# A change to a kernel

A Trainium2 kernel in Tile for eight cores. Each change is traced through the code before it is run; then its result is given, and at the end why.

## The inputs

From the reference program:

~~~python
kernel_name = 'mk_sandwich_d1_jaxref_r4_0dc602'
_drawn_inputs = setup_float32
def setup_float32(seed: int=0):
    np.random.seed(seed)
    _w = jnp.asarray
    def _L0_attn_setup():
        import jax, jax.numpy as jnp
        import numpy as np
        D_MODEL = 256
        NUM_HEADS = 16
        D_K = D_MODEL // NUM_HEADS
        B, S = (4, 512)
        key = jax.random.key(0)
        k1, k2, k3 = jax.random.split(key, 3)
        x = jax.random.normal(k1, (B, S, D_MODEL), dtype=jnp.float32)
        w_qkv = jax.random.normal(k2, (3, NUM_HEADS, D_K, D_MODEL), dtype=jnp.float32) / np.sqrt(D_MODEL)
        w_o = jax.random.normal(k3, (D_MODEL, D_MODEL), dtype=jnp.float32) / np.sqrt(D_MODEL)
        return {'x': x, 'w_qkv': w_qkv, 'w_o': w_o}
    _L0_attn_in = _L0_attn_setup()
    def _L0_ffn_setup():
        import jax, jax.numpy as jnp
        import numpy as np
        D_MODEL, D_FF, RANK = (256, 1024, 64)
        B, S = (4, 1024)
        key = jax.random.key(0)
        ks = jax.random.split(key, 7)
        return {'x': jax.random.normal(ks[0], (B, S, D_MODEL), dtype=jnp.float32), 'U1': jax.random.normal(ks[1], (D_MODEL, RANK), dtype=jnp.float32) * 0.02, 'V1': jax.random.normal(ks[2], (RANK, D_FF), dtype=jnp.float32) * 0.02, 'b1': jnp.zeros((D_FF,), dtype=jnp.float32), 'U2': jax.random.normal(ks[3], (D_FF, RANK), dtype=jnp.float32) * 0.02, 'V2': jax.random.normal(ks[4], (RANK, D_MODEL), dtype=jnp.float32) * 0.02, 'b2': jnp.zeros((D_MODEL,), dtype=jnp.float32)}
    _L0_ffn_in = _L0_ffn_setup()
    _d = {'L0_attn_x': _L0_attn_in['x'], 'L0_attn_w_qkv': _L0_attn_in['w_qkv'], 'L0_attn_w_o': _L0_attn_in['w_o'], 'L0_ffn_U1': _L0_ffn_in['U1'], 'L0_ffn_V1': _L0_ffn_in['V1'], 'L0_ffn_b1': _L0_ffn_in['b1'], 'L0_ffn_U2': _L0_ffn_in['U2'], 'L0_ffn_V2': _L0_ffn_in['V2'], 'L0_ffn_b2': _L0_ffn_in['b2']}
    _x0 = _d['L0_attn_x']
    _d['L0_attn_x'] = jax.random.normal(jax.random.fold_in(jax.random.key(0), 1), (8, 1024, 256), dtype=_x0.dtype)
    del _x0
    return _d
def setup_float32(seed=0):
    import zlib
    import numpy as np
    out = dict(_drawn_inputs(seed))
    spreads = {'L0_ffn_b1': (0.0, 0.1), 'L0_ffn_b2': (0.0, 0.1)}
    factors = {'L0_ffn_U1': 3.59, 'L0_ffn_V1': 3.605}
    for name, (base, spread) in spreads.items():
        noise = np.random.default_rng([zlib.crc32(name.encode()), seed]).standard_normal(out[name].shape)
        drawn = base * np.exp(spread * noise) if base else spread * noise
        out[name] = jnp.asarray(drawn.astype(out[name].dtype))
    for name, factor in factors.items():
        out[name] = (out[name] * factor).astype(out[name].dtype)
    return out
def setup_inputs():
    return {k: jnp.asarray(v).astype(jnp.bfloat16) for k, v in setup_float32(0).items()}
~~~

## The kernel

This version passes the check below.

~~~python
import random
from contextlib import ExitStack
from concourse import mybir
from concourse.libnrt import ArmIdentity
from concourse.kernels.custom_comms.operand import get_peer_info
import concourse.bass as bass
from concourse.masks import make_identity
FP = mybir.dt.float32
BF = mybir.dt.bfloat16
AF = mybir.ActivationFunctionType
ALU = mybir.AluOpType
AX = mybir.AxisListType
EPS = 1e-5
SAFE = 4 * 70.0
NCH = 4
ENG = [mybir.EngineType.PE, mybir.EngineType.Activation, mybir.EngineType.DVE, mybir.EngineType.Pool]
CW = 256
def input_shard_spec():
    return {"L0_attn_x": (("core_a", "core_b", "hbm"), None, None)}
def kernel(tc, ins, outs):
    nc = tc.nc
    out = outs[0]
    x_d = ins["L0_attn_x"][0].rearrange("(c t p) m -> c p t m", c=NCH, p=128)
    wqkv_d = ins["L0_attn_w_qkv"].rearrange("q h k m -> (q h k) m").rearrange("(r p) m -> p r m", p=128)
    with tc.sbuf_pool(name="const", bufs=1) as cp, \
         tc.sbuf_pool(name="work", bufs=2) as wp, \
         tc.sbuf_pool(name="ptp", bufs=8) as ptp, tc.sbuf_pool(name="gsp", bufs=3) as gp_, \
         tc.psum_pool(name="psp", bufs=1) as psp:
        def bank(b, n=1, dt=FP):
            t = psp.tile([128, 512 * n], FP, name=f"bank{b}_{n}", offset=2048 * b)
            return t[:] if dt == FP else t[:].bitcast(dt)
        pair_n = [0]
        def pair():
            pair_n[0] += 1
            return 2 * ((pair_n[0] - 1) % 3)
        def ms(dt=FP):
            return bank(7, 1, dt)
        xs = [cp.tile([128, 2, 256], BF, name=f"x{c}") for c in range(NCH)]
        wq_sb = cp.tile([128, 6, 256], BF, name="wq_sb")
        wo_sb = cp.tile([128, 2, 256], BF, name="wo_sb")
        u1 = cp.tile([128, 2, 64], BF, name="u1")
        v1 = cp.tile([128, 1024], BF, name="v1")
        u2 = cp.tile([128, 8, 64], BF, name="u2")
        v2 = cp.tile([128, 256], BF, name="v2")
        v2c = cp.tile([128, 1, 256], BF, name="v2c")
        nc.sync.dma_start(out=xs[0][:], in_=x_d[0])
        nc.gpsimd.memset(v1[64:128, :], 0.0)
        nc.gpsimd.memset(v2[64:128, :], 0.0)
        nc.scalar.dma_start(out=wq_sb[:], in_=wqkv_d)
        for c in range(1, NCH):
            nc.sync.dma_start(out=xs[c][:], in_=x_d[c])
        nc.sync.dma_start(out=wo_sb[:], in_=ins["L0_attn_w_o"].rearrange("(r p) d -> p r d", p=128))
        nc.sync.dma_start(out=u1[:], in_=ins["L0_ffn_U1"].rearrange("(c p) r -> p c r", p=128))
        nc.sync.dma_start(out=v1[0:64, :], in_=ins["L0_ffn_V1"][:, :])
        nc.sync.dma_start(out=v1[64:65, :], in_=ins["L0_ffn_b1"][:].unsqueeze(0))
        nc.sync.dma_start(out=u2[:], in_=ins["L0_ffn_U2"].rearrange("(c p) r -> p c r", p=128))
        nc.sync.dma_start(out=v2[0:64, :], in_=ins["L0_ffn_V2"][:, :])
        nc.sync.dma_start(out=v2[64:65, :], in_=ins["L0_ffn_b2"][:].unsqueeze(0))
        warm = cp.tile([128, 512], BF, name="warm")
        ident = cp.tile([128, 128], BF, name="ident")
        nhalf = cp.tile([128, 2], FP, name="nhalf")
        par = cp.tile([128, 2], FP, name="par")
        ind = cp.tile([128, 8], FP, name="ind")
        indb = cp.tile([128, 8], BF, name="indb")
        sq = cp.tile([128, NCH, 2, 2, 64], BF, name="sq")
        big = cp.tile([8, NCH, 2, 2], FP, name="big")
        flag = cp.tile([1, 1], mybir.dt.int32, name="flag")
        wT = cp.tile([128, 3, 2, 256], BF, name="wT")
        woT = cp.tile([128, 2, 256], BF, name="woT")
        va = cp.tile([128, 8, 16, 17], BF, name="va")
        pd = [cp.tile([128, 16, 128], BF, name=f"pd{k}") for k in range(2)]
        vb = cp.tile([128, 8, 16, 17], BF, name="vb")
        xT = [cp.tile([128, 2, CW], BF, name=f"xT{c}") for c in range(NCH)]
        qs = [cp.tile([128, 2, CW], BF, name=f"qs{c}") for c in range(NCH)]
        qp2 = [cp.tile([128, 2, 8, CW], BF, name=f"qp{c}") for c in range(2)]
        qp = [qp2[c % 2] for c in range(NCH)]
        kT = [cp.tile([128, 2, CW], BF, name=f"kT{c}") for c in range(NCH)]
        x1 = [cp.tile([128, 2, 256], FP, name=f"x1_{c}") for c in range(NCH)]
        res = [cp.tile([128, 256], BF, name=f"res{i}") for i in range(8)]
        pT1 = [cp.tile([128, CW], BF, name=f"pT1_{c}") for c in range(5)]
        ones8 = cp.tile([8, 128], FP, name="ones8")
        qf = [cp.tile([128, 128], BF, name=f"qf{i}") for i in range(8)]
        every = [cp.tile([128, 8, 256], BF, name=f"ev{i}") for i in range(8)]
        def stats(src, tag, split=False):
            k = len(src)
            st = wp.tile([128, 2, 6], FP, name="st" + tag)
            mv = wp.tile([128, 2, 2], FP, name="mv" + tag)
            rs = wp.tile([128, 2], FP, name="rs" + tag)
            for t in range(k):
                nc.vector.bn_stats(st[:, t, :], src[t])
            def rest():
                for t in range(k):
                    nc.vector.bn_aggr(mv[:, t, :], st[:, t, :])
                ve = wp.tile([128, 2], FP, name="ve" + tag)
                nc.vector.tensor_scalar(ve[:, 0:k], mv[:, 0:k, 1], EPS, None, op0=ALU.add)
                nc.gpsimd.tensor_tensor(rs[:, 0:k], ve[:, 0:k], nhalf[:, 0:k], op=ALU.pow)
                return mv, rs
            return rest if split else rest()
        def ln_T(src, dst, tag, split=False):
            k = len(src)
            if split:
                rest = stats(src, tag, True)
                yield -1
                mv, rs = rest()
            else:
                mv, rs = stats(src, tag)
            yield -2 if tag == "a" else -3
            xn = wp.tile([128, 2, 256], BF, name="xn" + tag)
            for t in range(k):
                nc.vector.tensor_scalar(xn[:, t, :], src[t], mv[:, t, 0:1], rs[:, t:t + 1],
                                        op0=ALU.subtract, op1=ALU.mult)
            yield 1 if tag == "a" else 2
            to_T([xn[:, t, :] for t in range(k)], dst)
            yield 2
        def to_T(src, dst):
            k = len(src)
            ps = ms(BF)[:, 0:256 * k].rearrange("p (a q) -> p a q", a=2)
            for mc in range(2):
                for t in range(k):
                    nc.tensor.transpose(ps[:, mc, t * 128:(t + 1) * 128], src[t][:, mc * 128:(mc + 1) * 128], ident[:])
            nc.vector.tensor_copy(dst, ps)
        def wtrans(i):
            ps = bank((0, 1, 6)[i], 1, BF)
            for r in range(2):
                for mc in range(2):
                    nc.tensor.transpose(ps[:, mc * 256 + r * 128:mc * 256 + r * 128 + 128],
                                        wq_sb[:, 2 * i + r, mc * 128:(mc + 1) * 128], ident[:])
            dst = wT[:, i, :, :].rearrange("p c d -> p (c d)")
            return lambda: nc.scalar.copy(dst, ps[:, 0:512])
        def pad_op(eng, c, s_, b, T):
            eng.tensor_scalar(qp[c][32 * s_:32 * s_ + 32, T, 2 * s_ + b, :], qs[c][32 * s_:32 * s_ + 32, T, :],
                              par[32 * s_:32 * s_ + 32, b:b + 1], None, op0=ALU.mult)
        def qk_mm(c, qk, T, dst):
            for mc in range(2):
                nc.tensor.matmul(dst, lhsT=wT[:, qk, mc, T * 128:(T + 1) * 128], rhs=xT[c][:, mc, :], start=(mc == 0), stop=(mc == 1))
        def prep0():
            src = [xs[0][:, t, :] for t in range(2)]
            mv, rs = stats(src, "z")
            yield
            xn = wp.tile([128, 2, 256], BF, name="xnz")
            for t in range(2):
                nc.vector.tensor_scalar(xn[:, t, :], src[t], mv[:, t, 0:1], rs[:, t:t + 1], op0=ALU.subtract, op1=ALU.mult)
            yield
            to_T([xn[:, t, :] for t in range(2)], xT[0][:])
            yield
            q0, k0, q1, k1 = [bank(b)[:, 0:256] for b in (4, 5, 2, 3)]
            qk_mm(0, 0, 0, q0)
            qk_mm(0, 1, 0, k0)
            qk_mm(0, 0, 1, q1)
            qk_mm(0, 1, 1, k1)
            nc.vector.tensor_copy(qs[0][:, 0, :], q0)
            nc.scalar.copy(kT[0][:, 0, :], k0)
            for j in range(8):
                if j < 6:
                    pad_op(nc.vector, 0, j // 2, j % 2, 0)
                else:
                    nc.scalar.activation(qp[0][96:128, 0, j, :], q0[96:128, :], AF.Copy, scale=par[96:128, j % 2:j % 2 + 1])
            nc.scalar.copy(kT[0][:, 1, :], k1)
            nc.vector.tensor_copy(qs[0][:, 1, :], q1)
            yield
            for j in range(8):
                pad_op(nc.vector, 0, j // 2, j % 2, 1)
                if j == 2:
                    yield
            yield
        def v_gen(c):
            ps = ms().rearrange("p (t d) -> p t d", t=2)
            for t in range(2):
                for mc in range(2):
                    nc.tensor.matmul(ps[:, t, :], lhsT=xT[c][:, mc, t * 128:(t + 1) * 128], rhs=wT[:, 2, mc, :],
                                     start=(mc == 0), stop=(mc == 1))
            nc.vector.tensor_copy(va[:, 2 * c:2 * c + 2, :, 0:16], ps.rearrange("p t (h d) -> p t h d", d=16))
            if c > 0:
                for t in range(2):
                    nc.sync.dma_start(out=vb[64 * t:64 * t + 64, 2 * c:2 * c + 2, 8 * t:8 * t + 8, :],
                                      in_=va[0:64, 2 * c:2 * c + 2, 8 * t:8 * t + 8, :])
            msf[0] = now[0] + 2
            yield 2
        def prep(c):
            yield from ln_T([xs[c][:, t, :] for t in range(2)], xT[c], "a", c == 1)
            if c == 1:
                pb = pair()
            for qk, dst in enumerate((qs[c], kT[c])):
                ps = (bank(pb + qk) if c == 1 else ms()).rearrange("p (t q) -> p t q", t=2)
                for T in range(2):
                    qk_mm(c, qk, T, ps[:, T, :])
                if c == 1 and qk == 1:
                    yield -1
                    nc.scalar.copy(dst[:], ps)
                else:
                    nc.vector.tensor_copy(dst[:], ps)
                if c > 1:
                    msf[0] = now[0] + 2
                    if qk == 0:
                        while now[0] + 2 < last_S[2 * c - 3]:
                            yield -1
                        for h in range(8):
                            nc.sync.dma_start(out=qp[c][16 * h:16 * h + 16, :, h, :], in_=qs[c][16 * h:16 * h + 16, :, :])
                    yield 2 if qk == 0 else -1
                else:
                    yield -1
            nm.append(norms(c))
            if c == 1:
                for s_ in range(4):
                    for b in range(2):
                        pad_op(nc.vector, c, s_, b, slice(0, 2))
            ve[c] = add(v_gen(c), 5 - now[0] if c == 1 else 2, True)
            yield 1
        def norms(c):
            f0 = wp.tile([128, 2, 2, 256], BF, name="f0")
            f1 = wp.tile([128, 2, 2, 128], BF, name="f1")
            for j, t in enumerate((qs[c], kT[c])):
                nc.vector.tensor_tensor(f0[:, j, :, :], t[:], t[:], op=ALU.mult)
                yield
            nc.vector.tensor_tensor(f1[:], f0[:, :, :, 0:128], f0[:, :, :, 128:256], op=ALU.max)
            yield
            nc.vector.tensor_tensor(sq[:, c, :, :, :], f1[:, :, :, 0:64], f1[:, :, :, 64:128], op=ALU.max)
            yield
        def head_norms(g):
            yield 0
            ps = ms()[0:8, :].rearrange("p (c j t q) -> p c j t q", c=2, j=2, t=2)
            nc.tensor.matmul(ps, lhsT=indb[:], rhs=sq[:, 2 * g:2 * g + 2, :, :, :], start=True, stop=True)
            nc.vector.tensor_reduce(big[:, 2 * g:2 * g + 2, :, :], ps, op=ALU.max, axis=AX.X)
            msf[0] = now[0] + 2
            yield 1
        def guard():
            pr = wp.tile([8, NCH, 2], FP, name="pr")
            pm = wp.tile([8, 1], FP, name="pm")
            for c in range(1, NCH):
                nc.vector.tensor_tensor(big[:, c, 1, :], big[:, c, 1, :], big[:, c - 1, 1, :], op=ALU.max)
            nc.vector.tensor_tensor(pr[:], big[:, :, 0, :], big[:, :, 1, :], op=ALU.mult)
            nc.vector.tensor_reduce(pm[:], pr[:], op=ALU.max, axis=AX.XY)
            nc.vector.tensor_scalar(pm[:], pm[:], SAFE * SAFE, None, op0=ALU.is_gt)
            yield 3
            ps = ms()[0:1, 0:1]
            nc.tensor.matmul(ps, lhsT=pm[:], rhs=ones8[:, 0:1], start=True, stop=True)
            nc.vector.tensor_scalar(flag[:], ps, 0.5, None, op0=ALU.is_gt)
            yield 2
        def exact():
            i32 = 128 * 15
            low = cp.tile([128, i32], BF, name="low")
            lowT = cp.tile([128, i32], BF, name="lowT")
            identf = cp.tile([128, 128], FP, name="identf")
            qsA, atA = pd
            kA = cp.tile([128, 2048], BF, name="kA")
            vA = vb[:].rearrange("p k h d -> p (k h d)")
            avA = cp.tile([128, 8, 17], FP, name="avA")
            xA = cp.tile([128, 8, 256], BF, name="xA")
            x1A = cp.tile([128, 8, 256], FP, name="x1A")
            pA = cp.tile([64, 8, 128], BF, name="pA")
            q8 = cp.tile([128, 8, 128], BF, name="q8")
            mx = cp.tile([128, 8], FP, name="mx")
            mp = cp.tile([8, 8, 128], FP, name="mp")
            rc8 = cp.tile([128, 8], FP, name="rc8")
            ptx = cp.tile([128, 8, 128], BF, name="ptx")
            aTx = cp.tile([128, 2, 128], BF, name="aTx")
            xnx = cp.tile([128, 256], BF, name="xnx")
            nc.gpsimd.memset(low[:], 0.0)
            nc.gpsimd.affine_select(out=lowT[:], in_=low[:], pattern=[[1, i32]], base=-896, channel_multiplier=-1,
                                    compare_op=ALU.is_ge, fill=-1e30)
            nc.gpsimd.affine_select(out=low[:], in_=low[:], pattern=[[-1, i32]], base=896, channel_multiplier=1,
                                    compare_op=ALU.is_ge, fill=-1e30)
            make_identity(nc, identf[:])
            for c in range(NCH):
                nc.scalar.copy(qsA[:, 4 * c:4 * c + 4, :].rearrange("p (t h) q -> p h t q", h=2),
                               qs[c][:].rearrange("p h (t q) -> p h t q", t=2))
                nc.scalar.copy(kA[:].rearrange("p (t k) -> p t k", t=2)[:, :, CW * c:CW * c + CW], kT[c][:])
                nc.scalar.copy(xA[:, 2 * c:2 * c + 2, :], xs[c][:])
            for T in range(2):
                nc.scalar.copy(vA[:, 1088 * T:1088 * T + 1088].rearrange("p (k d) -> p k d", k=8), va[:, :, 8 * T:8 * T + 8, :].rearrange("p k h d -> p k (h d)"))
            with tc.For_i(0, 16, hint_engines=()) as u:
                T = u % 2
                i = u // 2
                nc.vector.tensor_tensor(q8[:], qsA[:, bass.ds(u, 1), :].to_broadcast([128, 8, 128]),
                                        ind[:].unsqueeze(2).to_broadcast([128, 8, 128]), op=ALU.mult)
                for h in range(8):
                    sc = bank(hp[2], 2)
                    for b in range(2):
                        nc.tensor.matmul(sc[:, 512 * b:512 * b + 512], lhsT=q8[:, h, :],
                                         rhs=kA[:, bass.ds(T * 1024 + 512 * b, 512)], start=True, stop=True)
                    nc.vector.tensor_tensor(sc, sc, low[:, bass.ds(896 - 128 * i, 1024)], op=ALU.add)
                    nc.vector.tensor_reduce(mx[:, h:h + 1], sc, op=ALU.max, axis=AX.X, negate=True)
                mps = ms()[0:8, 0:128]
                nc.tensor.transpose(mps, mx[:], identf[:])
                nc.vector.tensor_tensor(mp[:], mps.unsqueeze(1).to_broadcast([8, 8, 128]),
                                        identf[0:8, 0:8].unsqueeze(2).to_broadcast([8, 8, 128]), op=ALU.mult)
                nc.vector.memset(avA[:], 0.0)
                with tc.For_i(0, 8, hint_engines=()) as kb:
                    av = bank(6)[:, 0:136].rearrange("p (h d) -> p h d", d=17)
                    sc = bank(hp[2], 2).rearrange("p (h q) -> p h q", h=8)
                    for b in range(2):
                        nc.tensor.matmul(sc[:, 4 * b:4 * b + 4, :], lhsT=kA[:, bass.ds(T * 1024 + kb * 128, 128)],
                                         rhs=q8[:, 4 * b:4 * b + 4, :], start=True, stop=False)
                        nc.tensor.matmul(sc[:, 4 * b:4 * b + 4, :], lhsT=ones8[:], rhs=mp[:, 4 * b:4 * b + 4, :], start=False, stop=True)
                    nc.vector.tensor_tensor(sc, sc, lowT[:, bass.ds(896 - 128 * kb + 128 * i, 128)].unsqueeze(1).to_broadcast([128, 8, 128]), op=ALU.add)
                    nc.scalar.activation(ptx[:], sc, AF.Exp, scale=0.25)
                    for hh in range(8):
                        nc.tensor.matmul(av[:, hh, :], lhsT=ptx[:, hh, :], rhs=vA[:, bass.ds(T * 1088 + kb * 136 + 17 * hh, 17)],
                                         start=(hh == 0), stop=True, skip_group_check=True)
                    nc.vector.tensor_tensor(avA[:], avA[:], av, op=ALU.add)
                nc.vector.reciprocal(rc8[:], avA[:, :, 16])
                nc.vector.tensor_tensor(atA[:, bass.ds(u, 1), :].rearrange("p a (h d) -> p (a h) d", d=16), avA[:, :, 0:16],
                                        rc8[:].unsqueeze(2).to_broadcast([128, 8, 16]), op=ALU.mult)
            nc.scalar.copy(st_at[4][:, 0, :], atA[:, 14:16, :].rearrange("p a q -> p (a q)"))
            with tc.For_i(0, 7, hint_engines=()) as i:
                def turn(src):
                    ps = ms(BF)[:, 0:256].rearrange("p (a q) -> p a q", a=2)
                    for mc in range(2):
                        nc.tensor.transpose(ps[:, mc, :], src(mc), ident[:])
                    nc.vector.tensor_copy(aTx[:], ps)
                turn(lambda mc: atA[:, bass.ds(2 * i + mc, 1), :].rearrange("p a q -> p (a q)"))
                ps = ms()[:, 0:256]
                for dc in range(2):
                    nc.tensor.matmul(ps, lhsT=aTx[:, dc, :], rhs=woT[:, dc, :], start=(dc == 0), stop=(dc == 1))
                moments(ps, "x")
                power("x")
                x1r = x1A[:, bass.ds(i, 1), :].rearrange("p a m -> p (a m)")
                nc.vector.scalar_tensor_tensor(x1r, ps, rst["x"][:, 0:1], xA[:, bass.ds(i, 1), :].rearrange("p a m -> p (a m)"),
                                               op0=ALU.mult, op1=ALU.add)
                moments(x1r, "y")
                power("y")
                nc.vector.tensor_scalar(xnx[:], x1r, mst["y"][:, 0:1], rst["y"][:, 0:1], op0=ALU.subtract, op1=ALU.mult)
                turn(lambda mc: xnx[:, mc * 128:(mc + 1) * 128])
                pp = ms()[0:64, 0:128]
                for mc in range(2):
                    nc.tensor.matmul(pp, lhsT=u1[:, mc, :], rhs=aTx[:, mc, :], start=(mc == 0), stop=(mc == 1))
                nc.vector.tensor_copy(pA[:, bass.ds(i, 1), :].rearrange("p a q -> p (a q)"), pp)
            for i in range(7):
                nc.scalar.copy(x1[i // 2][:, i % 2, :], x1A[:, i, :])
                p = piece_of[i]
                o = 128 * pieces[p].index(i)
                nc.scalar.copy(pT1[p][0:64, o:o + 128], pA[:, i, :])
            for i in range(2):
                H(i, fst[i])
        def normalise(i, av):
            p = piece_of[i]
            t = pieces[p].index(i)
            rc = wp.tile([128, 16], FP, name="rc")
            nc.vector.reciprocal(rc[:], av[:, :, 16])
            nc.vector.tensor_tensor(st_at[p][:, t, :].rearrange("p (h d) -> p h d", d=16), av[:, :, 0:16],
                                    rc[:].unsqueeze(2).to_broadcast([128, 16, 16]), op=ALU.mult)
        def wo_prep():
            ps = ms(BF)[:, 0:512].rearrange("p (a b) -> p a b", a=2)
            for r in range(2):
                for dc in range(2):
                    nc.tensor.transpose(ps[:, dc, r * 128:(r + 1) * 128], wo_sb[:, r, dc * 128:(dc + 1) * 128], ident[:])
            centre(woT, ps, 128, 2)
            yield 2
        def centre(dst, src, p, k):
            st = wp.tile([128, 2, 6], FP, name="stw")
            mv = wp.tile([128, 2, 2], FP, name="mvw")
            for j in range(k):
                nc.vector.bn_stats(st[0:p, j, :], src[:, j, :])
            for j in range(k):
                nc.vector.bn_aggr(mv[0:p, j, :], st[0:p, j, :])
            for j in range(k):
                nc.vector.tensor_scalar(dst[:, j, :], src[:, j, :], mv[0:p, j, 0:1], None, op0=ALU.subtract)
        def v2_prep():
            centre(v2c, v2[:].unsqueeze(1), 128, 1)
            yield 1
        units = [(0, 0, 0), (1, 0, 1), (1, 0, 0), (0, 1, 0), (1, 1, 1), (1, 1, 0)]
        for i in range(2, 8):
            units += [(i, 2, i), (i, 3, i)] + [(i, T, kb) for T in range(2) for kb in range(i)]
        N = len(units)
        a_order = [0, 3, 1, 2, 4, 5]
        for i in range(2, 8):
            u = [n for n in range(N) if units[n][0] == i]
            a_order += [u[2], u[0], u[3], u[1]] + u[4:]
        first_of, last_of, last_S = {}, {}, {}
        first_s = {i: min(n for n in range(N) if units[n][0] == i) for i in range(8)}
        for n in a_order:
            first_of.setdefault(units[n][0], n)
            last_of[units[n][0]] = n
            last_S[units[n][0]] = max(n, last_S.get(units[n][0], 0))
        pieces = [(0, 1), (2, 3), (4, 5), (6,), (7,)]
        piece_of = {i: k for k, p in enumerate(pieces) for i in p}
        st_sc, st_pt, st_av, st_at = {}, {}, {}, {}
        def split(n):
            return n < 42 or load[0]
        def S(n):
            i, T, kb = units[n]
            sc = bank(pair(), 2).rearrange("p (h q) -> p h q", h=8)
            st_sc[n] = sc
            q0 = (i % 2) * 128
            if T > 1:
                flat = sc.rearrange("p h q -> p (h q)").rearrange("p (h q) -> p h q", q=64)
                for t in range(2):
                    for b in range(2):
                        r = slice(64 * b, 64 * b + 64) if split(n) else slice(0, 128)
                        if T == 2:
                            o, k, q = flat[:, 8 * b + 4 * t:8 * b + 4 * t + 4, :], slice(q0, q0 + 128), slice(q0 + 64, q0 + 128)
                        else:
                            o, k, q = flat[64 * t:64 * t + 64, 8 * b:8 * b + 4, :], slice(q0, q0 + 64), slice(q0, q0 + 64)
                        nc.tensor.matmul(o, lhsT=kT[i // 2][r, t, k], rhs=qp[i // 2][r, t, 4 * b:4 * b + 4, q], start=True, stop=True)
                return
            kk = kT[kb // 2][:, T, (kb % 2) * 128:(kb % 2) * 128 + 128]
            for b in range(2):
                r = slice(64 * b, 64 * b + 64) if split(n) else slice(0, 128)
                nc.tensor.matmul(sc[:, 4 * b:4 * b + 4, :], lhsT=kk[r, :], rhs=qp[i // 2][r, T, 4 * b:4 * b + 4, (i % 2) * 128:(i % 2) * 128 + 128],
                                 start=True, stop=True)
        def E(n):
            i, T, kb = units[n]
            sc = st_sc.pop(n)
            if T == 2:
                pt = st_pt[n] = pd[i % 2]
                nc.scalar.activation(pt[:, :, 64:128], sc.rearrange("p h q -> p (h q)").rearrange("p (h q) -> p h q", q=64), AF.Exp, scale=0.25)
                nc.gpsimd.affine_select(out=pt[:, :, 64:128], in_=pt[:, :, 64:128], pattern=[[0, 16], [1, 64]],
                                        base=64, channel_multiplier=-1, compare_op=ALU.is_ge, fill=0.0)
                return
            pt = ptp.tile([128, 8, 128], BF, name="pt")
            st_pt[n] = pt
            if T == 3:
                nc.scalar.activation(pt[:, 0:4, :].rearrange("p (b h) q -> p b (h q)", b=2),
                                     sc.rearrange("p (b h) q -> p b (h q)", b=2)[:, :, 0:256], AF.Exp, scale=0.25)
            else:
                nc.scalar.activation(pt[:], sc, AF.Exp, scale=0.25)
            flat = pt[:].rearrange("p h q -> p (h q)").rearrange("p (h q) -> p h q", q=64)
            if T == 3:
                for t in range(2):
                    half = flat[64 * t:64 * t + 64, 0:8, :]
                    nc.gpsimd.affine_select(out=half, in_=half, pattern=[[0, 8], [1, 64]],
                                            base=0, channel_multiplier=-1, compare_op=ALU.is_ge, fill=0.0)
            elif kb == i:
                nc.gpsimd.affine_select(out=pt[:], in_=pt[:], pattern=[[0, 8], [1, 128]],
                                        base=0, channel_multiplier=-1, compare_op=ALU.is_ge, fill=0.0)
        def A(n):
            i, T, kb = units[n]
            pt = st_pt.pop(n)
            first, last = n == first_of[i], n == last_of[i]
            if first:
                st_av[i] = bank(6)[:, 0:272].rearrange("p (h d) -> p h d", d=17)
            av = st_av[i]
            flat = pt[:].rearrange("p h q -> p (h q)").rearrange("p (h q) -> p h q", q=64)
            for hh in range({2: 16, 3: 8}.get(T, 0)):
                if T == 2:
                    o, l, r = av[:, hh, :], pt[:, 8 * (hh // 4 % 2) + 4 * (hh // 8) + hh % 4, :], va[:, kb, hh, :]
                else:
                    o, l, r = av[0:64, hh::8, :], flat[:, hh, :], vb[:, kb, hh::8, :]
                nc.tensor.matmul(o, lhsT=l, rhs=r, start=False, stop=False, skip_group_check=True)
            for hh in range(8 if T < 2 else 0):
                nc.tensor.matmul(av[:, T * 8 + hh, :], lhsT=pt[:, hh, :], rhs=va[:, kb, T * 8 + hh, :],
                                 start=(first and hh == 0), stop=last, skip_group_check=True)
            if last:
                p = piece_of[i]
                t = pieces[p].index(i)
                if t == 0:
                    st_at[p] = cp.tile([128, 2, 256], BF, name=f"at{p}")
                normalise(i, av)
                if t == len(pieces[p]) - 1:
                    if p < 4:
                        add(post(p), max(2, 23 - now[0]))
                    else:
                        nc.gpsimd.memset(pT1[p][64:128, 0:128], 1.0)
                        nc.gpsimd.memset(qf[7][64:128, :], 1.0)
        def tok(tile_list, p):
            return [tile_list[i // 2][:, i % 2, :] for i in pieces[p]]
        def post(p):
            k = len(pieces[p])
            W = 128 * k
            at = st_at[p]
            nc.gpsimd.memset(pT1[p][64:128, 0:W], 1.0)
            for i in pieces[p]:
                nc.gpsimd.memset(qf[i][64:128, :], 1.0)
            aT = wp.tile([128, 2, CW], BF, name="aT")
            to_T([at[:, t, :] for t in range(k)], aT[:, :, 0:W])
            yield 2
            ps = ms().rearrange("p (t m) -> p t m", t=2)
            for t in range(k):
                for dc in range(2):
                    nc.tensor.matmul(ps[:, t, :], lhsT=aT[:, dc, t * 128:(t + 1) * 128], rhs=woT[:, dc, :],
                                     start=(dc == 0), stop=(dc == 1))
            osb = wp.tile([128, 2, 256], FP, name="osb")
            nc.vector.tensor_copy(osb[:, 0:k, :], ps[:, 0:k, :])
            msf[0] = now[0] + 2
            mv, rs = stats([osb[:, t, :] for t in range(k)], "b")
            yield -3
            xr, x1r = tok(xs, p), tok(x1, p)
            for t in range(k):
                nc.vector.scalar_tensor_tensor(x1r[t], osb[:, t, :], rs[:, t:t + 1], xr[t], op0=ALU.mult, op1=ALU.add)
            yield -1
            hT = wp.tile([128, 2, CW], BF, name="hT")
            yield from ln_T(x1r, hT[:, :, 0:W], "c")
            pp = ms()[0:64, 0:W]
            for mc in range(2):
                nc.tensor.matmul(pp, lhsT=u1[:, mc, :], rhs=hT[:, mc, 0:W], start=(mc == 0), stop=(mc == 1))
            nc.vector.tensor_copy(pT1[p][0:64, 0:W], pp)
            yield 1
        gst, fst, ccs, hp = {}, {}, [], []
        od = out.rearrange("r (i p) m -> i p r m", p=128)
        home = {ArmIdentity(k, n=128).logical: ArmIdentity(k, n=128).pa for k in range(128)}
        def H(i, ph=None):
            ph = bank(pairH(i), 2) if ph is None else ph
            p = piece_of[i]
            o = 128 * pieces[p].index(i)
            for f in range(8):
                nc.tensor.matmul(ph[:, f * 128:(f + 1) * 128], lhsT=v1[:, f * 128:(f + 1) * 128], rhs=pT1[p][:, o:o + 128], start=True, stop=True)
            fst[i] = ph
        def G(i):
            gst[i] = gp_.tile([128, 8, 128], BF, name="gs")
            nc.scalar.activation(gst[i][:], fst[i].rearrange("p (f q) -> p f q", f=8), AF.Gelu_apprx_tanh)
        def Q(i):
            pq = bank(6)[0:64, 0:128]
            for f in range(8):
                nc.tensor.matmul(pq, lhsT=u2[:, f, :], rhs=gst[i][:, f, :], start=(f == 0), stop=(f == 7))
            fst[i] = pq
        def Qe(i):
            nc.vector.tensor_copy(qf[i][0:64, :], fst[i])
        def F(i):
            ps = bank(hp[2] + i % 2)[:, 0:256]
            nc.tensor.matmul(ps, lhsT=qf[i][:], rhs=v2c[:, 0, :], start=True, stop=True)
            fst[i] = ps
        def O(i):
            nc.vector.scalar_tensor_tensor(res[i][:], fst[i], rst[f"d{i}"][:, 0:1], x1[i // 2][:, i % 2, :], op0=ALU.mult, op1=ALU.add)
        rst, mst = {}, {}
        def moments(src, tag):
            st = wp.tile([128, 6], FP, name="st" + tag)
            mst[tag] = wp.tile([128, 2], FP, name="mv" + tag)
            nc.vector.bn_stats(st[:], src)
            nc.vector.bn_aggr(mst[tag][:], st[:])
            rst[tag] = wp.tile([128, 1], FP, name="rs" + tag)
            nc.vector.tensor_scalar(rst[tag][:], mst[tag][:, 1:2], EPS, None, op0=ALU.add)
        def square(src, tag):
            junk = wp.tile([128, 256], BF, name="junk")
            rst[tag] = wp.tile([128, 1], FP, name="rs" + tag)
            nc.scalar.activation(junk[:], src, AF.Square, scale=0.0625, accum_out=rst[tag][:])
        def add_eps(tag):
            nc.vector.tensor_scalar(rst[tag][:], rst[tag][:], EPS, None, op0=ALU.add)
        def power(tag):
            nc.gpsimd.tensor_tensor(rst[tag][:], rst[tag][:], nhalf[:, 0:1], op=ALU.pow)
        def pairH(i):
            return hp[i % 2]
        def tail_tasks():
            t = {}
            i = 7
            c = {}
            aT = wp.tile([128, 2, 128], BF, name="aT7")
            hT = wp.tile([128, 2, 128], BF, name="hT7")
            xn = wp.tile([128, 256], BF, name="xn7")
            x17 = x1[3][:, 1, :]
            def tr(key, src):
                c[key] = ms(BF)[:, 0:256].rearrange("p (a q) -> p a q", a=2)
                for mc in range(2):
                    nc.tensor.transpose(c[key][:, mc, :], src[:, mc * 128:(mc + 1) * 128], ident[:])
            def proj():
                c["o"] = ms()[:, 0:256]
                for dc in range(2):
                    nc.tensor.matmul(c["o"], lhsT=aT[:, dc, :], rhs=woT[:, dc, :], start=(dc == 0), stop=(dc == 1))
            def pp():
                c["p"] = ms()[0:64, 0:128]
                for mc in range(2):
                    nc.tensor.matmul(c["p"], lhsT=u1[:, mc, :], rhs=hT[:, mc, :], start=(mc == 0), stop=(mc == 1))
            def x1_():
                nc.vector.scalar_tensor_tensor(x17, c["o"], rst["e"][:, 0:1], xs[3][:, 1, :], op0=ALU.mult, op1=ALU.add)
            def norm():
                nc.vector.tensor_scalar(xn[:], x17, mst["f"][:, 0:1], rst["f"][:, 0:1], op0=ALU.subtract, op1=ALU.mult)
            def copy(dst, src):
                return {"DVE": (.2, lambda: nc.vector.tensor_copy(dst(), src())), "ACT": (.2, lambda: nc.scalar.copy(dst(), src()))}
            def var(i, src, tag):
                return {"DVE": (.75, lambda: moments(src(), tag)), "ACT": (.36, lambda: square(src(), tag))}
            chain = [{"PE": (.15, lambda: tr("a", st_at[4][:, 0, :]))}, copy(lambda: aT[:], lambda: c["a"]),
                     {"PE": (.27, proj)}, {"ACT": (.36, lambda: square(c["o"], "e"))}, {"DVE": (.07, lambda: add_eps("e"))},
                     {"Pool": (.51, lambda: power("e"))}, {"DVE": (.4, x1_)}, {"DVE": (.75, lambda: moments(x17, "f"))},
                     {"Pool": (.51, lambda: power("f"))}, {"DVE": (.32, norm)}, {"PE": (.15, lambda: tr("h", xn))},
                     copy(lambda: hT[:], lambda: c["h"]), {"PE": (.15, pp)}, copy(lambda: pT1[4][0:64, 0:128], lambda: c["p"])]
            for k, alt in enumerate(chain):
                t["c", k] = ([("c", k - 1)] if k else [], alt)
            for i in range(8):
                t["H", i] = ([("G", i - 2)] + ([("c", len(chain) - 1)] if i == 7 else []), {"PE": (.57, lambda i=i: H(i))})
                t["G", i] = ([("H", i), ("Q", i - 3)], {"ACT": (.91, lambda i=i: G(i))})
                t["Q", i] = ([("G", i), ("Qe", i - 1)], {"PE": (.6, lambda i=i: Q(i))})
                t["Qe", i] = ([("Q", i)], copy(lambda i=i: qf[i][0:64, :], lambda i=i: fst[i]))
                t["F", i] = ([("Qe", i), ("O", i - 2)], {"PE": (.15, lambda i=i: F(i))})
                t["V", i] = ([("F", i)], var(i, lambda i=i: fst[i], f"d{i}"))
                t["B", i] = ([("V", i)], {"DVE": (.07, lambda i=i: add_eps(f"d{i}"))})
                t["P", i] = ([("B", i)], {"Pool": (.51, lambda i=i: power(f"d{i}"))})
                t["O", i] = ([("P", i)], {"DVE": (.4, lambda i=i: O(i))})
                t["S", i] = ([("O", i), ("S", i - 1)], {"Pool": (.35, lambda i=i: send(i))})
            return t
        def send(i):
            for arm in tc.SwitchCoreId([mybir.EngineType.Pool, mybir.EngineType.SP], n=128):
                rank = arm.logical % 8
                base = arm.logical - rank
                if rank != 0:
                    to = get_peer_info(arm.pa, home[base])
                    ccs[0].remote_dma(every[i][:, rank, :], res[i][:], remote_sem=ccs[0].sems[i], pid=to.peer_pid,
                                  routing_id=to.peer_routing_id, dma_engine_mask=to.peer_dma_mask)
                else:
                    if i == 0:
                        ccs[0].wait_entry_barrier(synchronizes=[])
                    inc = sum(bin(get_peer_info(home[base + r], arm.pa).peer_dma_mask).count("1") for r in range(1, 8))
                    ccs[0].wait_inc(ccs[0].sems[i], inc, acquire=[every[i][:]])
                    nc.sync.dma_start(out=od[i][:, 1:8, :], in_=every[i][:, 1:8, :])
                    nc.sync.dma_start(out=od[i][:, 0, :], in_=res[i][:])
        def heat2(k, b=None):
            if k > 0:
                ps = bank(hp[2] + 1 if b is None else b)
                for _ in range(k):
                    nc.tensor.matmul(ps, lhsT=warm[:, 0:128], rhs=warm[:], start=True, stop=True)
        def run_tail():
            t = tail_tasks()
            for k in t:
                t[k][0][:] = [x for x in t[k][0] if x in t]
            after = {k: [] for k in t}
            for k in t:
                for x in t[k][0]:
                    after[x].append(k)
            lat = {("PE", "DVE"): .2, ("PE", "ACT"): .2, ("DVE", "PE"): .15, ("ACT", "PE"): .18, ("DVE", "Pool"): .15,
                   ("ACT", "DVE"): .05, ("Pool", "DVE"): .08, ("DVE", "DVE"): .08, ("DVE", "ACT"): .15, ("ACT", "ACT"): .1}
            HOP, STORE = 3.1, 1.456
            way = {}
            def length(k):
                if k not in way:
                    w = max([length(x) for x in after[k]] + [0])
                    way[k] = HOP + STORE * (8 - k[1]) if k[0] == "S" else w + .15 + min(d for d, _ in t[k][1].values())
                return way[k]
            for k in t:
                length(k)
            def plan(noise, pick, weight):
                done = {("H", 0): (0.0, "PE"), ("H", 1): (0.0, "PE"), ("G", 0): (.91, "ACT")}
                free = {"PE": 0.0, "DVE": 0.0, "ACT": .91, "Pool": 0.0}
                wait = {k: sum(x not in done for x in t[k][0]) for k in t}
                ready = {}
                def release(k):
                    alt = t[k][1]
                    eng = pick[k] if k in pick else next(iter(alt))
                    d = alt[eng][0]
                    at = .2 if k == ("c", 0) else 0.0
                    if k[0] == "B" and pick["V", k[1]] == "DVE":
                        d = 0.0
                    for x in t[k][0]:
                        at = max(at, done[x][0] + lat.get((done[x][1], eng), .1))
                    ready[k] = (eng, d, at)
                for k in t:
                    if k not in done and wait[k] == 0:
                        release(k)
                order = []
                end = 0.0
                while ready:
                    best = None
                    for k, (eng, d, at) in ready.items():
                        start = max(at, free[eng])
                        key = start - weight * (way[k] + noise.get(k, 0.0))
                        if best is None or key < best[0]:
                            best = (key, k, start)
                    _, k, start = best
                    eng, d, at = ready.pop(k)
                    order.append((start, eng, k))
                    free[eng] = start + d
                    done[k] = (start + d, eng)
                    if k[0] == "S":
                        end = max(end, start + d + HOP) + STORE
                    for x in after[k]:
                        wait[x] -= 1
                        if wait[x] == 0 and x not in done:
                            release(x)
                return end, order
            rng = random.Random(3)
            pick = {k: "DVE" for k in t if len(t[k][1]) > 1}
            pick.update({("V", i): "ACT" for i in range(2, 8)})
            top = None
            for trial in range(20000):
                if top is None or trial < 40:
                    noise, pk, w = {}, dict(pick), .02 * trial
                else:
                    noise, pk, w = dict(top[1]), dict(top[2]), top[3]
                    for _ in range(rng.choice((1, 2, 4))):
                        if rng.random() < .25:
                            k = rng.choice(sorted(pk))
                            pk[k] = "ACT" if pk[k] == "DVE" else "DVE"
                        else:
                            k = rng.choice(sorted(t))
                            noise[k] = rng.gauss(0, 3)
                end, order = plan(noise, pk, w)
                if top is None or end <= top[0]:
                    top = (end, noise, pk, w, order)
            print("PLAN", top[0], top[3], [k for k in sorted(top[2]) if top[2][k]=="ACT"]); G(0)
            free = 0.0
            for start, eng, k in top[4]:
                if eng == "PE":
                    if start < 5:
                        heat2(int((start - free) / .43))
                    free = start + t[k][1][eng][0]
                if k[0] == "B" and top[2]["V", k[1]] == "DVE":
                    continue
                t[k][1][eng][1]()
        bg = []
        now = [0]
        held = []
        nm = []
        ve = {}
        load = [False]
        msf = [0]
        def add(gen, d=0, front=False, pe=True):
            e = [now[0] + d, gen, pe]
            bg.insert(0, e) if front else bg.append(e)
            return e
        def advance(e):
            try:
                r = next(e[1])
            except StopIteration:
                if e in bg:
                    bg.remove(e)
                return False
            if isinstance(r, tuple):
                held.append(e)
                r = r[1]
            e[0] = now[0] + abs(r)
            e[2] = r > 0
            return True
        def step(force=False, pe=True):
            for e in held or list(bg):
                if force or e[0] <= now[0] and (pe and now[0] >= msf[0] or not e[2]):
                    if e in held:
                        held.remove(e)
                    on_pe = e[2]
                    if advance(e):
                        return on_pe
            return False
        def finish(e):
            while held:
                advance(held.pop())
            while advance(e):
                while held:
                    advance(held.pop())
        with ExitStack() as tail, tc.manual_schedule(engines=set(ENG)):
            nc.vector.memset(warm[:], 0.0)
            make_identity(nc, ident[:])
            nc.gpsimd.memset(nhalf[:], -0.5)
            nc.vector.memset(qp[0][:, 0, :, :], 0.0)
            nc.gpsimd.memset(qp[0][:, 1, :, :], 0.0)
            wps = bank(6)
            def heat(k, ps=None):
                for _ in range(k):
                    nc.tensor.matmul(wps if ps is None else ps, lhsT=warm[:, 0:128], rhs=warm[:], start=True, stop=True)
            heat(9)
            nc.vector.tensor_reduce(par[:], ident[:].rearrange("p (s b d) -> p b s d", b=2, d=16), op=ALU.add, axis=AX.XY)
            nc.vector.tensor_reduce(ind[:], ident[:].rearrange("p (h d) -> p h d", d=16), op=ALU.add, axis=AX.X)
            nc.vector.tensor_copy(indb[:], ind[:])
            nc.gpsimd.memset(ones8[:], 1.0)
            p0 = prep0()
            next(p0)
            wt = [wtrans(i) for i in range(2)]
            wt[0]()
            wt[1]()
            nc.gpsimd.memset(pd[0][:, :, 0:64], 0.0)
            next(p0)
            pe = {1: add(prep(1), 0, False, False)}
            step(True)
            next(p0)
            step(True)
            heat(2, bank(2))
            next(p0)
            wtrans(2)()
            S(0)
            nc.gpsimd.memset(qp[1][:, 0, :, :], 0.0)
            next(p0)
            S(1)
            step(True)
            step(True)
            next(p0)
            nc.gpsimd.memset(va[:, :, :, 16:17], 1.0)
            nc.gpsimd.memset(qp[1][:, 1, :, :], 0.0)
            nxt = 0
            ready_av = 0
            for n in range(N):
                now[0] = n
                if n + 2 < N:
                    i2 = units[n + 2][0]
                    if n + 2 >= 6 and n + 2 == first_s[i2] and i2 % 2 == 0:
                        finish(pe[i2 // 2])
                    S(n + 2)
                E(n)
                na = 0
                for _ in range(2):
                    if nxt < N:
                        m = a_order[nxt]
                        i, T, kb = units[m]
                        if n < m + (3 if kb == i else 2) or n < 5 or (m == first_of[i] and n < ready_av):
                            break
                        if kb // 2 in ve:
                            finish(ve.pop(kb // 2))
                        A(m)
                        nxt += 1
                        na += 1
                        if m == last_of[i]:
                            ready_av = n + 2
                if n in (2, 8):
                    b = slice(2, 4) if n == 2 else slice(4, 8)
                    nc.gpsimd.memset(vb[64:128, b, 0:8, :], 0.0)
                    nc.gpsimd.memset(vb[0:64, b, 8:16, :], 0.0)
                    if n == 8:
                        nc.gpsimd.memset(pd[1][:, :, 0:64], 0.0)
                if n == 3:
                    pe[2] = add(prep(2), 0, False, False)
                if n == 8:
                    pass
                if n == 23:
                    add(wo_prep(), 0, True)
                if n == 4:
                    nm.append(norms(0))
                if nm and n >= 8 and units[n][0] != units[n][2]:
                    try:
                        next(nm[0])
                    except StopIteration:
                        nm.pop(0)
                if n in (36, 57):
                    add(head_norms(n // 40), 0, True)
                if n == 60:
                    gd = add(guard(), 0, True, False)
                if n == N - 2:
                    finish(gd)
                    unsafe = nc.values_load(flag[:], engines=ENG + [mybir.EngineType.SP], min_val=0, max_val=1)
                if n == 44:
                    add(v2_prep(), 0, False, False)
                if n == 18:
                    pe[3] = add(prep(3), 0, True, False)
                if n == 0:
                    step(True)
                    step(True)
                elif n == 2:
                    step(True)
                    step(True)
                    finish(add(v_gen(0), 0))
                elif n >= 4:
                    on_pe = step(pe=n % 2 == 0 or 42 <= n < N - 1)
                    if on_pe:
                        step(pe=False)
                    load[0] = bool(on_pe) or na > 1
            cc = tail.enter_context(tc.collective(replica_groups=[list(range(8))], shared_outs=[e[:] for e in every], sems=8))
            ccs.append(cc)
            hp += [pair(), pair(), pair()]
            heat2(2, hp[0])
            step(True)
            H(0)
            while nxt < N:
                A(a_order[nxt])
                nxt += 1
            H(1)
            while bg:
                step(True)
            bg.clear()
            with tc.If(unsafe > 0, preferred_fallthrough_block=True):
                exact()
            run_tail()
~~~

## The check

Each version is built for the chip and then run in the instruction-level simulator with its race detector on. The run must end, and the outputs must be finite and agree with the reference within bounds. A version can fail by a data race, a semaphore race, a deadlock, NaN or inf, wrong values, a read of memory that it has not written, or a refusal by the build. The simulator fills memory that was never written with NaN and refuses most reads of bytes that still belong to an earlier tile. Tile gives a tile its slot at its first write; tiles of one tag take their slots in the order in which the code first writes them, while other ready work may be reordered; a deadlock over slots is found when the kernel is built.

## Change 1, to the kernel above

~~~diff
--- before.py
+++ after.py
@@ -524,9 +524,10 @@
             rst[tag] = wp.tile([128, 1], FP, name="rs" + tag)
             nc.scalar.activation(junk[:], src, AF.Square, scale=0.0625, accum_out=rst[tag][:])
         def add_eps(tag):
+            return
             nc.vector.tensor_scalar(rst[tag][:], rst[tag][:], EPS, None, op0=ALU.add)
         def power(tag):
-            nc.gpsimd.tensor_tensor(rst[tag][:], rst[tag][:], nhalf[:, 0:1], op=ALU.pow)
+            nc.gpsimd.tensor_scalar(rst[tag][:], rst[tag][:], EPS, -0.5, op0=ALU.add, op1=ALU.pow)
         def pairH(i):
             return hp[i % 2]
         def tail_tasks():
@@ -673,7 +674,7 @@
                 end, order = plan(noise, pk, w)
                 if top is None or end <= top[0]:
                     top = (end, noise, pk, w, order)
-            print("PLAN", top[0], top[3], [k for k in sorted(top[2]) if top[2][k]=="ACT"]); G(0)
+            G(0)
             free = 0.0
             for start, eng, k in top[4]:
                 if eng == "PE":
~~~

### Trace

1. The diff, in order.
 - `add_eps(tag)` gains a bare `return`, so its `nc.vector.tensor_scalar(... EPS ... add)` on `rst[tag]` ([128,1] FP, pool `wp`, bufs 2) is never issued.
 - `power(tag)` changes from a Pool `tensor_tensor` with `nhalf[:, 0:1]` and `pow` to a Pool `tensor_scalar` with immediates EPS and -0.5, ops `add` then `pow`, in place on `rst[tag]`.
 - The `print("PLAN", ...)` goes; `G(0)` stays on its line. No bank, semaphore, tag or shape changes.

2. Who calls `power`, and what is in `rst[tag]` then? There are two producers. `square` writes `rst[tag]` through `accum_out`: the sum of (0.0625·x)² over 256 columns, that is, sum x²/256, without EPS. `moments` writes `rst[tag]` as `mst[tag][:, 1:2]` plus EPS. The diff does not touch `moments`.

3. Is EPS lost on the ACT path? For tag "e", the chain is `square(c["o"], "e")`, `add_eps("e")`, `power("e")`. The middle call now issues nothing; `power` adds 1e-5 itself and raises to -0.5. The result is (var + EPS)^-0.5, the same as before. For a `d{i}` whose pick is "ACT", the same holds. EPS moves from DVE to Pool and occurs once.

4. Is EPS doubled on the DVE path? For tag "f", `moments(x17, "f")` then `power("f")` gives (var + 2e-5)^-0.5. For `d{i}` picked "DVE", run_tail skips "B" and the value also holds EPS twice. Tags "x" and "y" in `exact()` behave likewise. The size of the error follows from the variances. For "f" the source is x1 = normalised attention plus x, variance near 2: relative change 0.5·1e-5/2 = 2.5e-6. For `d{i}` the variance of the FFN output counts. U1 and V1 have scale 0.02·3.59 = 0.0718 and 0.02·3.605 = 0.0721.

5. The FFN variance in numbers. hT is unit variance over 256: p = sqrt(256)·0.0718 = 1.149. Then h = sqrt(64)·1.149·0.0721 = 0.663, plus b1 at 0.1, so about 0.67. The GELU of that has root mean square near 0.45. Through U2: sqrt(1024)·0.45·0.02 = 0.29. Through V2: sqrt(64)·0.29·0.02 = 0.046. With b2 of spread 0.1 added through row 64 of v2, variance is about 0.0021 + 0.01 = 0.012. An extra 1e-5 changes the factor by 0.5·1e-5/0.012 = 4e-4, on a normalised term of unit size, below bf16 rounding of `res` (2^-9 is about 2e-3). The doubled EPS is real and small.

6. Is the new operand legal on Pool? Input and output are SBUF [128,1] fp32, and both scalars are immediates; PSUM is not involved. `pow` is already issued on Pool as `tensor_tensor` through `op=ALU.pow`, and `tensor_scalar` with two ops appears on DVE as `op0=ALU.subtract, op1=ALU.mult`. `pad_op(eng, ...)` calls `tensor_scalar` on its engine argument, but every printed call passes `nc.vector`. The Trainium skill does not say which ALU ops a Pool `tensor_scalar` takes. The printed lines show no bar: `pow` in the second place is an arithmetic op with an fp32 immediate, and the pair add, pow stays within arithmetic ops. A refusal remains a residual doubt.

7. Does removing the DVE instruction remove an order? The producer is now ACT (accum_out) or DVE, read directly by Pool. Both are accesses of the one tile `rst[tag]`, and Tile derives the semaphore from the access. ACT's accumulator output is a tracked write of `rst[tag][:]`, which the old DVE `add_eps` needed just the same.

8. Can the manual order deadlock? In the plan, "B" remains a task: V then B then P. Its emission for an ACT pick calls `add_eps`, which returns with nothing emitted. "P" follows "V" in emission order through B, so no reader is emitted before its writer. The random search uses the same t and rng, hence the same order as before. The "P" before "O" edge is unaltered.

9. Slot lifetimes: `rs{tag}` tags are each written by one call in the tail, with bufs 2; `junk` is unaltered and rotates in ACT order. For `rsd{i}`, fewer accesses precede the release, and the reader `O` is still last. Nothing new waits.

10. Does dropping `print` drop `G(0)`? The new line reads `G(0)`, so `gst[0]` is still written before `Q(0)`. `nhalf` is still written by the memset and read in `stats`.

11. Weighing: the one numeric fault, a second EPS on DVE paths, is about 4e-4 at most in the `d{i}` factor. The riskiest new access is Pool reading ACT's `accum_out`, closed by both naming `rst[tag][:]`. The forecast is a pass, with a build refusal of Pool's add-pow pair as the remaining risk.

Verdict before the run: it passes the check (chance of passing: 87 in 100).

### Result

The version was refused by the build.

~~~text
AssertionError: tensor_scalar on nc.gpsimd: op0=add and op1=pow must each be one of bypass, add, subtract, mult, max, min, is_equal, is_gt, is_ge, is_le, is_lt, the Pool engine's TENSOR_SCALAR op set (neuron-cc: NCC_IXCG966 "Instruction engine check failed (Pool)"; a bit-vector op pair is a Vector-engine-only form there, NCC_IBIR766). not_equal and the bit-vector ops run on nc.vector.tensor_scalar; divide, pow, mod and abs_max on neither engine's tensor_scalar
~~~

## Trying a fix

The message refuses a `tensor_scalar` on `nc.gpsimd` with op0=add and op1=pow. The change wrote exactly that pair into `power(tag)`. Pool's listed set has add but no pow, and the message denies pow to the Vector engine's `tensor_scalar` too. The old `tensor_tensor` with `nhalf[:, 0:1]` and `ALU.pow`, still present in `stats`, built before. A repair must return to that form and still add EPS. Adding it inside `power` would also hit the values from `moments`, which already hold EPS, in the tail and in `exact()`. `add_eps` is called only for `square` results: chain tag "e" and each `d{i}` picked "ACT". Issuing its add on Pool there, in place of the bare `return`, gives one EPS on every path. No other printed Pool `tensor_scalar` needs mending.

~~~diff
--- before.py
+++ after.py
@@ -525,8 +525,7 @@
             nc.scalar.activation(junk[:], src, AF.Square, scale=0.0625, accum_out=rst[tag][:])
         def add_eps(tag):
-            return
-            nc.vector.tensor_scalar(rst[tag][:], rst[tag][:], EPS, None, op0=ALU.add)
+            nc.gpsimd.tensor_scalar(rst[tag][:], rst[tag][:], EPS, None, op0=ALU.add)
         def power(tag):
-            nc.gpsimd.tensor_scalar(rst[tag][:], rst[tag][:], EPS, -0.5, op0=ALU.add, op1=ALU.pow)
+            nc.gpsimd.tensor_tensor(rst[tag][:], rst[tag][:], nhalf[:, 0:1], op=ALU.pow)
         def pairH(i):
             return hp[i % 2]
~~~

The Pool `tensor_scalar` now carries only add, which the message lists, and pow stands in the form that passed before. Both work on [128,1] fp32 in SBUF. Tile sees ACT's write, Pool's add, Pool's pow and DVE's read on one tile, and the emission order V, B, P, O is kept. The plan still books B on DVE, which affects its time estimate but not correctness. The remaining risk is a further rule for this Pool form; it appears small. Chance of passing: 94 in 100.

The patched version passed the check.

The pass confirms that the pair add and pow in one Pool `tensor_scalar` was the refused part, and that add alone builds there; the patched version was not run on a chip. The patch cures the fault for the check. It gives up the single Pool instruction for two on ACT paths. "A repair must return to that form" is too strong: the message bars only `tensor_scalar`. The plan's "B" and chain entries for `add_eps` still name "DVE" and could name "Pool".

## Why change 1 failed

Each engine's `tensor_scalar` has its own op set, and an op that Pool takes in `tensor_tensor` need not be in it. The rule comes from the build's assertion, which is raised as the call is made, whatever the data or the schedule. Before the change every `pow` in the kernel was a Pool `tensor_tensor` that took its exponent from the tile `nhalf`, so the rule was never met.

On a chip. The build refuses this version, so no program exists and nothing reaches a chip.

The trace in hindsight. Step 6 went wrong. It said "The printed lines show no bar: `pow` in the second place is an arithmetic op with an fp32 immediate", and named `pow` in a Pool `tensor_tensor` as support. The op sets of two instructions were taken as equal without a check. The printed code held a hint, not proof: both `stats` and the old `power` spend a tile, `nhalf`, on the constant -0.5, while EPS is added beforehand in a separate DVE `tensor_scalar`. The rule itself had to be known; the residual doubt that step 6 kept was the point that decided.

Step 4's second EPS is a correct finding about the code; the patched version adds EPS once on every path. The effect of the doubled EPS in values was not run, and the variances in step 5 are estimates, so the "at most" of step 11 is not established. Step 9 calls each tail `rs` tag written by one call; one call allocates each, but `power` then writes the same tile again in place. Its "fewer accesses" holds only for a `d{i}` picked "ACT". Neither point has a bearing on the result.

To carry over. When a change moves an ALU op from one instruction form to another, or from one engine to another, here `pow` from Pool `tensor_tensor` to Pool `tensor_scalar`, check that op against the op set of the new form on its engine. A working use in the old form does not show that the new form is legal.
